# A change to a kernel

A Trainium2 kernel in raw Bass. Each change is traced through the code before it is run; then its result is given, and at the end why.

## The inputs

From the reference program:

~~~python
kernel_name = 'mk_seq_postln_d2_jaxref_r8_9a316b'
~~~

The reference program's inputs, by name, type and shape:

~~~text
L0_attn_x: float32 [16, 256, 128]
L0_attn_q_w: float32 [16, 64, 128]
L0_attn_q_b: float32 [16, 1, 64]
L0_attn_k_w: float32 [16, 64, 128]
L0_attn_k_b: float32 [16, 1, 64]
L0_attn_v_w: float32 [16, 64, 128]
L0_attn_v_b: float32 [16, 1, 64]
L0_attn_l_w: float32 [128, 1024]
L0_attn_l_b: float32 [1, 128]
L0_ffn_gate_w: float32 [64, 128]
L0_ffn_gate_bias: float32 [64]
L0_ffn_Wg: float32 [64, 88, 128]
L0_ffn_Wu: float32 [64, 88, 128]
L0_ffn_Wd: float32 [64, 128, 88]
L0_ffn_Sg: float32 [176, 128]
L0_ffn_Su: float32 [176, 128]
L0_ffn_Sd: float32 [128, 176]
L1_attn_wq: float32 [128, 128]
L1_attn_bq: float32 [128]
L1_attn_wk: float32 [128, 128]
L1_attn_bk: float32 [128]
L1_attn_wv: float32 [128, 128]
L1_attn_bv: float32 [128]
L1_attn_wo: float32 [128, 128]
L1_attn_bo: float32 [128]
L1_attn_rot_cos: float32 [512, 4]
L1_attn_rot_sin: float32 [512, 4]
L1_ffn_CB: float32 [128, 128]
L1_ffn_SCB: float32 [128]
L1_ffn_bias: float32 [128]
~~~

## The kernel

This version passes the check below. Parts that the changes do not touch are left out, as marked.

~~~python
import concourse.bass as bass
from concourse import mybir
from contextlib import ExitStack
FP32 = mybir.dt.float32
F32R = mybir.dt.float32r
ALU = mybir.AluOpType
ACT = mybir.ActivationFunctionType
AX = mybir.AxisListType
P = 128
NB, S, D = 16, 256, 128
TOK = NB * S
NT = TOK // P
# ... lines 13 to 15 left out
NJ = H0 // 2
# ... lines 17 to 30 left out
GRP = 4
W32 = 32
def build(nc, t):
    t_out = t["out"]
    with ExitStack() as ctx:
        def sb(name, shape, dt=FP32, stage=ctx):
            return stage.enter_context(nc.sbuf_tensor(name, shape, dt))
        def sem(name):
            return ctx.enter_context(nc.semaphore(name))
# ... lines 40 to 56 left out
        sb = lambda name, shape, dt=FP32: ctx_sb(name, shape, dt, st_w)
# ... lines 58 to 64 left out
        sb = lambda name, shape, dt=FP32: ctx_sb(name, shape, dt, st_a)
# ... lines 66 to 70 left out
        qb = sb("qb", [P, NJ])
        qb8 = sb("qb8", [P, NJ])
        kb_ = sb("kb", [P, NJ])
# ... lines 74 to 120 left out
        sb = ctx_sb
        st_b = ExitStack()
        sb = lambda name, shape, dt=FP32: ctx_sb(name, shape, dt, st_b)
# ... lines 124 to 129 left out
        h_lo = [sb(f"h_lo{i}", [P, TILE], F32R) for i in range(2)]
        oT = sb("oT", [P, TILE])
        y2 = sb("y2", [P, SUB, D])
        x2s = sb("x2s", [P, SUB, D])
        x2Ts = sb("x2Ts", [P, TILE])
        st_b.close()
        st_w.close()
        sb = ctx_sb
        st_c = ExitStack()
        sb = lambda name, shape, dt=FP32: ctx_sb(name, shape, dt, st_c)
        c_w = [sb(f"c_w{i}", [P, CH, W32]) for i in range(3)]
        c_ws = [sb(f"c_ws{i}", [P, CH, W32]) for i in range(2)]
        c_wt = [sb(f"c_wt{i}", [P, CH, W32]) for i in range(4)]
        c_wr = [sb(f"c_wr{i}", [P, CH, W32]) for i in range(2)]
        c_b = sb("c_b", [P, 3, CH])
        c_bs = sb("c_bs", [P, 2, CH])
        c_bt = sb("c_bt", [P, 4, CH])
        c_br = sb("c_br", [P, 3, CH])
        c_cos = sb("c_cos", [P, W32])
        c_sin = sb("c_sin", [P, W32])
        c_sgn = sb("c_sgn", [P, W32])
        c_sins = sb("c_sins", [P, W32])
        c_cosp = sb("c_cosp", [P, 1])
        c_sinp = sb("c_sinp", [P, 1])
        c_sgnp = sb("c_sgnp", [P, 1])
        c_sinsp = sb("c_sinsp", [P, 1])
        c_spec = sb("c_spec", [P, 3])
        c_low = sb("c_low", [P, 2])
        c_wo = sb("c_wo", [P, D])
        c_bo = sb("c_bo", [P, D])
        c_cb = sb("c_cb", [P, D])
        c_scb = sb("c_scb", [P, D])
        c_scale = sb("c_scale", [P, D])
        c_fb = sb("c_fb", [P, D])
        x_kv = sb("x_kv", [P, 2 * S])
        x_q = sb("x_q", [P, 2 * S])
        qk_st = sb("qk_st", [P, 2, 8, 2, CH, HT])
        v_st = sb("v_st", [P, 8, CH, HT])
# ... lines 168 to 173 stand in the diff
        mx_pad = sb("mx_pad", [P, TB, GRP, W32])
        vt = [sb(f"vt{i}", [P, 4, TB, P]) for i in range(2)]
        pt = [sb(f"pt{i}", [P, GRP, TB, S]) for i in range(2)]
        aT = [sb(f"aT{i}", [P, 4, S]) for i in range(2)]
        den = sb("den", [P, TB, H1])
        an = sb("an", [P, TB, D])
        anT = sb("anT", [P, S])
        xr3 = sb("xr3", [P, TB, D])
        xr3b = sb("xr3b", [P, TB, D])
        y3 = sb("y3", [P, TB, D])
        x3s = sb("x3s", [P, TB, D])
        x3b = sb("x3b", [P, TB, D])
        x3T = sb("x3T", [P, S])
        z0 = sb("z0", [P, TB, D])
        z1 = sb("z1", [P, TB, D])
        res = sb("res", [P, TB, D])
        ln_st = [sb(f"ln_st{i}", [P, TB, 6]) for i in range(2)]
        ln_mv = [sb(f"ln_mv{i}", [P, TB, 2]) for i in range(2)]
        ln_ve = [sb(f"ln_ve{i}", [P, TB]) for i in range(2)]
        ln_rs = [sb(f"ln_rs{i}", [P, TB]) for i in range(2)]
        st_c.close()
        sb = ctx_sb
        ps_qk, ps_s, ps_c, ps_v, ps_o = bank[0], bank[1:5], bank[5], bank[6], bank[7]
        consts = sem("consts")
        const_ready = sem("const_ready")
        zeros_ready = sem("zeros_ready")
        x_all = sem("x_all")
        xv_loaded = sem("xv_loaded")
        xr_loaded = sem("xr_loaded")
        xrl_ready = sem("xrl_ready")
        qb8_ready = sem("qb8_ready")
        v_done = sem("v_done")
        v_ready = sem("v_ready")
        qk_done = sem("qk_done")
        qk_ready = sem("qk_ready")
        s_done = sem("s_done")
        max_ready = sem("max_ready")
# ... lines 211 to 236 left out
        def a_v_part(b, half, kb):
            n = 2 * half + kb
# ... lines 239 to 246 left out
            if kb == 0 and half == 0:
                pe.wait_ge(xv_loaded, 16 * (b + 1))
            nc.tensor.matmul(ps_v[:, :], xv[:, kb * P:(kb + 1) * P], wv[:, half * 512:(half + 1) * 512],
# ... lines 250 to 259 left out
        def a_scores(b, j):
# ... lines 261 to 265 left out
            for h in range(2):
                for kb in range(TB):
                    last = nc.tensor.matmul(ps_s[2 * (j % 2) + h][:, kb * S:(kb + 1) * S],
                                            k_sb[j % 2][:, kb * P:(kb + 1) * P], q_sb[j % 2][:, h, :],
                                            start=True, stop=True)
                last.then_inc(s_done, 1)
        def a_pv(b, j):
# ... lines 273 to 278 left out
            for kb in range(TB):
                for h in range(2):
                    lo = h * P0
                    last = nc.tensor.matmul(ps_c[lo:lo + P0, (j % 2) * S:(j % 2 + 1) * S],
                                            vn_sb[j % 2][:, kb, h, :], e_sb[j % 2][:, h, kb, :],
                                            start=(kb == 0), stop=(kb == TB - 1))
# ... lines 285 to 342 left out
        def a_qk_out(b, j):
            g = 8 * b + j
            nc.scalar.wait_ge(qk_done, g + 1)
            for h in range(2):
                lo = h * P0
                nc.scalar.activation(q_sb[j % 2][lo:lo + P0, h, :], ps_qk[lo:lo + P0, 0:S], ACT.Identity,
                                     bias=qb8[lo:lo + P0, j:j + 1], scale=0.125).then_inc(qk_ready, 1)
            nc.scalar.activation(k_sb[j % 2][:, :], ps_qk[:, S:2 * S], ACT.Identity, bias=kb_[:, j:j + 1],
                                 scale=1.0).then_inc(qk_ready, 1)
        def a_exp(b, j):
            g = 8 * b + j
            for h in range(2):
                nc.scalar.wait_ge(max_ready, 2 * g + h + 1)
                for kb in range(TB):
                    last = nc.scalar.activation(e_sb[j % 2][:, h, kb, :],
                                                ps_s[2 * (j % 2) + h][:, kb * S:(kb + 1) * S], ACT.Exp,
                                                bias=nmax[:, j, kb, h:h + 1], scale=1.0,
                                                accum_out=esum[:, j, kb, h:h + 1])
# ... lines 361 to 400 left out
        def a_v_out(b, half, kb):
            nc.vector.wait_ge(v_done, 4 * b + 2 * half + kb + 1)
# ... lines 403 to 405 left out
            nc.vector.tensor_tensor(v_sb[:, kb, cols], ps_v[:, :], vb[:, cols], ALU.add).then_inc(v_ready, 1)
# ... lines 407 to 606 left out
        def three(out, c, which, hi, lo, start, stop):
            nc.tensor.matmul(out, w_lo[:, c, which, :], hi, start=start, stop=False)
            nc.tensor.matmul(out, w_hi[:, c, which, :], lo, start=False, stop=False)
# ... lines 610 to 792 left out
        def b_load(n, par):
            sp = nc.sync
            if past(n, 0, 1):
                sp.wait_ge(x_lo_ready, n)
            sp.dma_start(xf[:, :], x1T_d[:, bass.ds(n * TILE, TILE)]).then_inc(xf_loaded, 16)
            if not (isinstance(n, int) and n < 2):
                sp.wait_ge(r_done, NCR * (n - 1))
            sp.dma_start(rw_in[par][:, :].bitcast(FP32), rwT_d[:, bass.ds(n * TILE, TILE)]).then_inc(rw_loaded[par], 16)
        def b_load_res(n):
            sp = nc.sync
            if past(n, 0, 1):
                sp.wait_ge(y2_ready, n)
            sp.dma_start(xres[:], x1_d.rearrange("(n p) d -> p n d", p=P)[:, bass.ds(n * SUB, SUB), :]
                         ).then_inc(xres_loaded, 16)
        def b_store(n):
            sp = nc.sync
            sp.wait_ge(x2_ready, SUB * (n + 1))
            sp.dma_start(x2_d.rearrange("(n p) d -> p n d", p=P)[:, bass.ds(n * SUB, SUB), :],
                         x2s[:]).then_inc(x2_stored, 16)
            sp.wait_ge(x2T_ready, n + 1)
            sp.dma_start(x2T_d[:, bass.ds(n * TILE, TILE)], x2Ts[:, :]).then_inc(x2T_stored, 16)
        def b_raw(c):
            if c >= 2:
                nc.sync.wait_ge(lo_ready, c - 1)
            nc.sync.dma_start(w_raw[:, c % 2], t["w_all"][:, c * 3 * P:(c + 1) * 3 * P]
                              .rearrange("p (a m) -> p a m", a=3)).then_inc(raw_loaded[c % 2], 16)
        def b_sp():
            sp = nc.sync
            sp.wait_ge(x1T_stored, 16 * NB)
            sp.wait_ge(x1_stored, 16 * NB)
            sp.wait_ge(rwT_stored, 16 * NB)
            b_load(0, 0)
            for c in range(NC):
                b_raw(c)
                if c == 8:
                    b_load(1, 1)
                    b_load_res(0)
            with sp.Fori(0, NTILE // 2 - 1) as k:
                n = k * 2 + 1
                b_load(n + 1, 0)
                b_load_res(n)
                b_store(n - 1)
                b_load(n + 2, 1)
                b_load_res(n + 1)
                b_store(n)
            b_load_res(NTILE - 1)
            b_store(NTILE - 2)
            b_store(NTILE - 1)
            sp.wait_ge(x2_stored, 16 * NTILE)
            sp.wait_ge(x2T_stored, 16 * NTILE)
        ps_m, ps_x, ps_pv, ps_p, ps_tr, ps_tail = bank[0:2], bank[2:4], bank[4], bank[5], bank[6], bank[7]
        NPAIR = NB // 2
        c_loaded = sem("c_loaded")
        c_prep = sem("c_prep")
        pad_ready = sem("pad_ready")
        x_kv_loaded = sem("x_kv_loaded")
        x_q_loaded = sem("x_q_loaded")
        p_done = sem("p_done")
# ... lines 851 to 856 stand in the diff
        pad_set = sem("pad_set")
        t_done = sem("t_done")
        q_x_ready = sem("q_x_ready")
        x_done = sem("x_done")
        p_exp_ready = sem("p_exp_ready")
        pv_done = sem("pv_done")
        aT_ready = sem("aT_ready")
        atr_done = sem("atr_done")
        den_ready = sem("den_ready")
        an_ready = sem("an_ready")
        anT_done = sem("anT_done")
        anT_ready = sem("anT_ready")
        wo_done = sem("wo_done")
        xr3_loaded = sem("xr3_loaded")
        xr3b_ready = sem("xr3b_ready")
        y3_ready = sem("y3_ready")
        x3_ready = sem("x3_ready")
        x3b_ready = sem("x3b_ready")
        x3T_done = sem("x3T_done")
        x3T_ready = sem("x3T_ready")
        cb_done = sem("cb_done")
        z0_ready = sem("z0_ready")
        z1_ready = sem("z1_ready")
        res_ready = sem("res_ready")
        ln_st_ready = [sem(f"ln_st_ready{i}") for i in range(2)]
        ln_mv_ready = [sem(f"ln_mv_ready{i}") for i in range(2)]
        ln_ve_ready = [sem(f"ln_ve_ready{i}") for i in range(2)]
        ln_rs_ready = [sem(f"ln_rs_ready{i}") for i in range(2)]
        out_stored = sem("out_stored")
        def whole(b):
            return isinstance(b, int)
        USES = [{(0, 0): ("vt", 0, 0), (0, 1): ("vt", 1, 0), (0, 2): ("k", 0, 1), (0, 3): ("k", 1, 1),
                 (1, 0): ("vt", 2, 0), (1, 1): ("vt", 3, 0), (1, 3): ("k", 2, 1), (2, 0): ("k", 3, 1),
                 (2, 2): ("v", 0, 1), (3, 0): ("v", 1, 1)},
                {(0, 1): ("q", 0, 2), (0, 3): ("v", 2, 1), (1, 1): ("v", 3, 1), (1, 3): ("q", 1, 2),
                 (2, 1): ("q", 2, 2), (3, 0): ("q", 3, 2)}]
        START = [("q", i, 1) for i in range(4)] + [("k", i, 1) for i in range(4)] + [("v", i, 1) for i in range(2)]
        def wanted(p, what, ahead):
            return not whole(p) or 0 <= p + ahead < NPAIR
        def use(p, u, k):
            if not whole(p):
                return 16 * (p + 1) + 10 * u + k
            n = 0
            for pp in range(-1, p + 1):
                for uu in range(2):
                    uses = START if (pp, uu) == (-1, 0) else list(USES[uu].values())
                    if (pp, uu) == (p, u):
                        return n + sum(wanted(pp, w, a) for w, _, a in uses[:k])
                    n += sum(wanted(pp, w, a) for w, _, a in uses)
        def c_project(p, what, part, n, ahead):
            pe = nc.tensor
            pe.wait_ge(p_ready, n)
            src = x_q if what == "q" else x_kv
            if what == "q":
                pe.wait_ge(x_q_loaded, 16 * (p + ahead + 1))
            else:
                pe.wait_ge(x_kv_loaded, 16 * (p + ahead + 1))
            w = c_w[2] if what == "v" else c_wr["qk".index(what)]
            xs = src[:, :].rearrange("p (a g i) -> p a g i", a=8, g=GRP)
            for i in range(4):
                for g in range(GRP):
                    last = nc.tensor.matmul(ps_p[W32 * g:W32 * (g + 1), i * P:(i + 1) * P], w[:, 4 * part + i, :],
                                            xs[:, :, g, :], start=True, stop=True, skip_group_check=True)
            last.then_inc(p_done, 1)
        def c_vt(p, part, n):
            nc.tensor.wait_ge(p_ready, n)
            for k in range(4):
                src = v_st[:, 2 * part + k // 2].rearrange("p c i -> p (c i)")
                last = nc.tensor.transpose(ps_p[:, k * P:(k + 1) * P], src[:, (k % 2) * P:(k % 2 + 1) * P],
                                           ident[:, :])
            last.then_inc(p_done, 1)
        def c_m(b, u, j, g):
            pe = nc.tensor
# ... lines 930 to 942 stand in the diff
            pe.wait_ge(pad_set, 2 * (4 * b + j + 1))
            if not (whole(b) and 4 * b + j == 0):
                pe.wait_ge(q_x_ready, 4 * b + j)
            for qb in range(TB):
                last = nc.tensor.transpose(ps_tr[:, qb * P:(qb + 1) * P],
                                           mx_pad[:, qb].rearrange("p g w -> p (g w)"), ident[:, :])
            last.then_inc(t_done, 1)
        def c_x(b, u, j, g):
            pe = nc.tensor
            n = 16 * b + 4 * j + g
            if g == 0:
# ... lines 954 to 964 stand in the diff
            pe.wait_ge(p_exp_ready, 16 * b + 4 * j + 4)
            pe.wait_ge(p_ready, use(p, 0, (2 if j >= 2 else 1) if u == 0 else 6))
            if not (whole(b) and 4 * b + j == 0):
                pe.wait_ge(aT_ready, 4 * b + j)
            for kb in range(TB):
                for g in range(GRP):
                    lo = W32 * g
                    last = nc.tensor.matmul(ps_pv[lo:lo + W32, 0:S], vt[u][:, j, kb, lo:lo + W32],
                                            pt[j % 2][:, g, kb, :], start=(kb == 0), stop=(kb == TB - 1))
            last.then_inc(pv_done, 1)
        def c_atr(t, u, tb):
            pe = nc.tensor
            if tb == 0:
                pe.wait_ge(aT_ready, 4 * t + 4)
                if not (whole(t) and t == 0):
                    pe.wait_ge(z0_ready, t)
            else:
                pe.wait_ge(an_ready, 2 * t + 1)
            for j in range(4):
                last = nc.tensor.transpose(ps_tail[:, j * P:(j + 1) * P], aT[u][:, j, tb * P:(tb + 1) * P],
                                           ident[:, :])
            last.then_inc(atr_done, 1)
        def c_anT(t):
            nc.tensor.wait_ge(an_ready, 2 * t + 2)
            for tb in range(TB):
                last = nc.tensor.transpose(ps_tail[:, tb * P:(tb + 1) * P], an[:, tb, :], ident[:, :])
            last.then_inc(anT_done, 1)
        def c_wo_mm(t):
            nc.tensor.wait_ge(anT_ready, t + 1)
            for tb in range(TB):
                last = nc.tensor.matmul(ps_tail[:, tb * P:(tb + 1) * P], anT[:, tb * P:(tb + 1) * P], c_wo[:, :],
                                        start=True, stop=True)
            last.then_inc(wo_done, 1)
        def c_x3T(t):
            nc.tensor.wait_ge(x3_ready, 2 * t + 2)
            for tb in range(TB):
                last = nc.tensor.transpose(ps_tail[:, tb * P:(tb + 1) * P], x3s[:, tb, :], ident[:, :])
# ... lines 1002 to 1008 left out
        def has(b):
            return not whole(b) or 0 <= b < NB
        def c_pe(b, u, p):
            for j in range(4):
                for g in range(GRP):
                    if has(b + 1):
                        c_m(b + 1, 1 - u, j, g)
                    if has(b):
                        c_x(b, u, j, g)
                    if (j, g) in USES[u]:
                        what, part, ahead = USES[u][j, g]
                        n = use(p, u, list(USES[u]).index((j, g)))
                        if wanted(p, what, ahead):
# ... lines 1022 to 1025 left out
                    if g == 1:
                        if j == 0 and has(b):
                            c_t(b, 3)
                        if j > 0 and has(b + 1):
                            c_t(b + 1, j - 1)
                    if g == 2:
                        if j == 0 and has(b - 1):
                            c_pv(b - 1, 1 - u, p if u else p - 1, 3)
                        if j > 0 and has(b):
                            c_pv(b, u, p, j - 1)
                    if has(b - 1):
# ... lines 1037 to 1062 left out
        def c_vt_out(b, p, part, n):
            act = nc.scalar
            act.wait_ge(p_done, n + 1)
            if part >= 2 and not (whole(b) and b == 0):
# ... lines 1067 to 1069 left out
        def c_exp(b, j, g):
            act = nc.scalar
            act.wait_ge(x_done, 16 * b + 4 * j + g + 1)
            if g == 0 and not (whole(b) and 4 * b + j < 2):
                act.wait_ge(pv_done, 4 * b + j - 1)
            act.activation(pt[j % 2][:, g].rearrange("p k q -> p (k q)"), ps_x[g % 2][:, :], ACT.Exp,
                           scale=float(D1) ** -0.5).then_inc(p_exp_ready, 1)
        def c_aT_out(b, u, j):
            nc.scalar.wait_ge(pv_done, 4 * b + j + 1)
            nc.scalar.copy(aT[u][:, j, :].rearrange("p (i c) -> p c i", c=CH),
                           ps_pv[:, 0:S].rearrange("p (c i) -> p c i", c=CH)).then_inc(aT_ready, 1)
        def c_anT_out(t):
            nc.scalar.wait_ge(anT_done, t + 1)
            nc.scalar.copy(anT[:, :], ps_tail[:, 0:S]).then_inc(anT_ready, 1)
        def c_x3T_out(t):
            nc.scalar.wait_ge(x3T_done, t + 1)
            nc.scalar.copy(x3T[:, :], ps_tail[:, 0:S]).then_inc(x3T_ready, 1)
        def c_act(b, u, p):
            for j in range(4):
                for g in range(GRP):
                    if has(b):
                        c_exp(b, j, g)
                    if (j, g) in USES[u]:
                        what, part, ahead = USES[u][j, g]
                        n = use(p, u, list(USES[u]).index((j, g)))
                        if wanted(p, what, ahead):
                            if what == "vt":
                                c_vt_out(b, p, part, n)
                            else:
                                c_project_out(p, u, what, part, n, ahead)
                    if g == 3:
                        if j == 0 and has(b - 1):
                            c_aT_out(b - 1, 1 - u, 3)
                        if j > 0 and has(b):
                            c_aT_out(b, u, j - 1)
                    if has(b - 1):
                        if (j, g) == (2, 0):
                            c_anT_out(b - 1)
                        if (j, g) == (3, 2):
                            c_x3T_out(b - 1)
        def c_split(b, u, j):
            v = nc.vector
# ... lines 1112 to 1118 stand in the diff
                v.scalar_tensor_tensor(dst[u][:, j, :], qk_hi[j % 2][:, k, :].bitcast(FP32), c_low[:, k:k + 1],
                                       src, ALU.mult, ALU.add).then_inc(split_ready, 1)
        def c_max(b, j, g):
            v = nc.vector
            v.wait_ge(m_done, 16 * b + 4 * j + g + 1)
            v.tensor_reduce(mx[j % 2][:, :, g], ps_m[g % 2][:, :].rearrange("p (t k) -> p t k", t=TB), AX.X,
                            ALU.max).then_inc(mx_ready, 1)
        def c_pad(b, j):
            v = nc.vector
            n = 4 * b + j
            v.wait_ge(mx_ready, 4 * (n + 1))
            v.tensor_copy(mx_hi[:], mx[j % 2][:]).then_inc(mx_hi_ready, 1)
            v.wait_ge(mx_hi_ready, n + 1)
            if not (whole(b) and n == 0):
                v.wait_ge(t_done, n)
            v.tensor_copy(mx_pad[:, :, :, 0:19:18], mx_hi[:].bitcast(FP32).unsqueeze(3)
                          .broadcast_to([P, TB, GRP, 2])).then_inc(pad_set, 1)
            v.tensor_tensor(mx_pad[:, :, :, 9], mx[j % 2][:], mx_hi[:].bitcast(FP32),
                            ALU.subtract).then_inc(pad_set, 1)
        def c_q_x(b, u, j):
            v = nc.vector
            v.wait_ge(t_done, 4 * b + j + 1)
            v.tensor_tensor(q_x[u][:, j, :], ps_tr[:, 0:S], q_m[u][:, j, :].bitcast(FP32),
                            ALU.add).then_inc(q_x_ready, 1)
        def c_an(t, tb):
            v = nc.vector
            v.wait_ge(atr_done, 2 * t + tb + 1)
            heads = ps_tail[:, :].rearrange("p (h w) -> p h w", w=W32)
            v.reciprocal(den[:, tb, :], heads[:, :, 0]).then_inc(den_ready, 1)
            v.wait_ge(den_ready, 2 * t + tb + 1)
            if not (whole(t) and t == 0):
                v.wait_ge(anT_done, t)
            v.tensor_tensor(an[:, tb, :].rearrange("p (h d) -> p h d", d=D1), heads[:, :, 1:1 + D1],
                            den[:, tb, :].unsqueeze(2).broadcast_to([P, H1, D1]), ALU.mult).then_inc(an_ready, 1)
        def c_stats(i, t, y, ready):
            v = nc.vector
            v.wait_ge(ready, t + 1)
            for tb in range(TB):
                v.bn_stats(ln_st[i][:, tb, :], y[:, tb, :]).then_inc(ln_st_ready[i], 1)
            v.wait_ge(ln_st_ready[i], TB * (t + 1))
            own_wait()
            for tb in range(TB):
                v.bn_aggr(ln_mv[i][:, tb, :], ln_st[i][:, tb, :]).then_inc(ln_mv_ready[i], 1)
        def c_norm(i, t, y, dst, done):
            v = nc.vector
            v.wait_ge(ln_rs_ready[i], t + 1)
            for tb in range(TB):
                v.tensor_scalar(dst[:, tb, :], y[:, tb, :], ln_mv[i][:, tb, 0:1], ln_rs[i][:, tb:tb + 1],
                                ALU.subtract, ALU.mult).then_inc(done, 1)
        def c_y3(t):
            v = nc.vector
            v.wait_ge(wo_done, t + 1)
            v.wait_ge(xr3b_ready, t + 1)
            v.tensor_tensor(y3[:], ps_tail[:, 0:S].rearrange("p (t d) -> p t d", t=TB), xr3b[:],
                            ALU.add).then_inc(y3_ready, 1)
        def c_z(t):
            v = nc.vector
            v.wait_ge(cb_done, t + 1)
            v.tensor_tensor(z0[:], ps_tail[:, 0:S].rearrange("p (t d) -> p t d", t=TB),
                            c_scale[:].unsqueeze(1).broadcast_to([P, TB, D]), ALU.mult).then_inc(z0_ready, 1)
            v.wait_ge(z0_ready, t + 1)
            v.wait_ge(x3b_ready, t + 1)
            v.tensor_tensor(z1[:], z0[:], x3b[:], ALU.add).then_inc(z1_ready, 1)
        def c_dve(b, u, p):
            for j in range(4):
                for g in range(GRP):
                    if has(b + 1):
                        c_max(b + 1, j, g)
                    if g == 1:
                        if j == 0 and has(b):
# ... lines 1189 to 1195 stand in the diff
                            c_split(b + 2, u, 0)
                    if g == 3 and has(b + 1):
                        c_pad(b + 1, j)
                    if has(b - 2):
                        if (j, g) == (0, 0):
                            c_z(b - 2)
                        if (j, g) == (0, 1):
                            c_stats(1, b - 2, z1, z1_ready)
                        if (j, g) == (0, 3):
                            if not (whole(b) and b == 2):
                                nc.vector.wait_ge(out_stored, 16 * (b - 2))
                            c_norm(1, b - 2, z1, res, res_ready)
                    if has(b - 1):
                        if (j, g) == (1, 1):
                            c_an(b - 1, 0)
                        if (j, g) == (1, 2):
                            c_an(b - 1, 1)
                        if (j, g) == (2, 1):
                            c_y3(b - 1)
                        if (j, g) == (2, 2):
                            c_stats(0, b - 1, y3, y3_ready)
                        if (j, g) == (3, 0):
                            c_norm(0, b - 1, y3, x3s, x3_ready)
        def c_hi(b, u, j):
            po = nc.gpsimd
            n = 4 * b + j
            po.wait_ge(p_ready, 16 * (b // 2) + 8)
            if not (whole(b) and n < 2):
                po.wait_ge(split_ready, 2 * (n - 1))
            par = (b // 2) % 2
            po.tensor_tensor(qk_hi[j % 2][:].rearrange("p k q -> p (k q)"),
                             qk_st[:, bass.ds(par, 1), 4 * u + j].rearrange("p o k c i -> p (o k c i)"),
                             one[:, 0:1].broadcast_to([P, 2 * S]), ALU.mult).then_inc(hi_ready, 1)
        def c_rs(i, t):
            po = nc.gpsimd
            po.wait_ge(ln_mv_ready[i], TB * (t + 1))
            po.tensor_tensor(ln_ve[i][:, :], ln_mv[i][:, :, 1], eps[:, 0:TB], ALU.add).then_inc(ln_ve_ready[i], 1)
            po.wait_ge(ln_ve_ready[i], t + 1)
            po.tensor_tensor(ln_rs[i][:, :], ln_ve[i][:, :], minus_half[:, 0:TB], ALU.pow).then_inc(ln_rs_ready[i], 1)
        def c_xr3b(t):
            po = nc.gpsimd
            po.wait_ge(xr3_loaded, 16 * (t + 1))
            if not (whole(t) and t == 0):
                po.wait_ge(y3_ready, t)
            po.tensor_tensor(xr3b[:], xr3[:], c_bo[:].unsqueeze(1).broadcast_to([P, TB, D]),
                             ALU.add).then_inc(xr3b_ready, 1)
        def c_x3b(t):
            po = nc.gpsimd
            po.wait_ge(x3_ready, TB * (t + 1))
            if not (whole(t) and t == 0):
                po.wait_ge(z1_ready, t)
            po.tensor_tensor(x3b[:], x3s[:], c_fb[:].unsqueeze(1).broadcast_to([P, TB, D]),
                             ALU.add).then_inc(x3b_ready, 1)
        def c_pool(b, u, p):
            for j in range(4):
                if j == 0 and has(b - 2):
                    c_rs(1, b - 2)
                if j < 3 and has(b + 1):
                    c_hi(b + 1, 1 - u, j + 1)
                if j == 3 and has(b + 2):
                    c_hi(b + 2, u, 0)
                if has(b - 1):
                    if j == 1:
                        c_xr3b(b - 1)
                    if j == 2:
                        c_rs(0, b - 1)
                    if j == 3:
                        c_x3b(b - 1)
        def c_load_kv(p):
            if not (whole(p) and p < 1):
                nc.sync.wait_ge(p_done, use(p - 2, 1, 3))
            nc.sync.dma_start(x_kv[:, :], x2T_d[:, bass.ds(p * 2 * S, 2 * S)]).then_inc(x_kv_loaded, 16)
        def c_load_q(p):
            if not (whole(p) and p < 1):
                nc.sync.wait_ge(p_done, 4 if whole(p) and p == 1 else use(p - 3, 1, 6))
            nc.sync.dma_start(x_q[:, :], x2T_d[:, bass.ds(p * 2 * S, 2 * S)]).then_inc(x_q_loaded, 16)
        def c_load_res(t):
            if not (whole(t) and t == 0):
                nc.sync.wait_ge(xr3b_ready, t)
            nc.sync.dma_start(xr3[:], x2_d.rearrange("(n p) d -> p n d", p=P)[:, bass.ds(t * TB, TB), :]
                              ).then_inc(xr3_loaded, 16)
        def c_store(t):
# ... lines 1278 to 1293 stand in the diff
            for dst, name in loads:
                sp.dma_start(dst[:].rearrange("p c w -> p (c w)"), t[name]).then_inc(c_loaded, 16)
            sp.dma_start(c_b[:].rearrange("p k c -> p (k c)"), t["c_b"]).then_inc(c_loaded, 16)
            sp.dma_start(c_bs[:].rearrange("p k c -> p (k c)"), t["c_bs"]).then_inc(c_loaded, 16)
            for dst, name in [(c_cos, "c_cos"), (c_sin, "c_sin"), (c_sgn, "c_sgn")]:
                sp.dma_start(dst[:, :], t[name].broadcast_to([P, W32])).then_inc(c_loaded, 16)
            for dst, name in [(c_bo, "c_bo"), (c_scb, "c_scb"), (c_fb, "c_fb")]:
                sp.dma_start(dst[:, :], t[name].broadcast_to([P, D])).then_inc(c_loaded, 16)
            for dst, name in [(c_cosp, "c_cosp"), (c_sinp, "c_sinp"), (c_sgnp, "c_sgnp"), (c_spec, "c_spec"),
                              (c_low, "c_low"), (c_wo, "c_wo"), (c_cb, "c_cb")]:
                sp.dma_start(dst[:, :], t[name]).then_inc(c_loaded, 16)
            return len(loads) + 2 + 3 + 3 + 7
        def c_prepare():
# ... lines 1307 to 1313 stand in the diff
            v.wait_ge(c_prep, 3)
            wide = lambda a: a[:].unsqueeze(1).broadcast_to([P, CH, W32])
            for k in range(2):
                v.tensor_tensor(c_wt[2 * k][:], c_w[k][:], wide(c_cos), ALU.mult).then_inc(c_prep, 1)
                v.tensor_tensor(c_wt[2 * k + 1][:], c_ws[k][:], wide(c_sins), ALU.mult).then_inc(c_prep, 1)
                v.tensor_scalar(c_bt[:, 2 * k], c_b[:, k], c_cosp[:, 0:1], None, ALU.mult).then_inc(c_prep, 1)
                v.tensor_scalar(c_bt[:, 2 * k + 1], c_bs[:, k], c_sinsp[:, 0:1], None, ALU.mult).then_inc(c_prep, 1)
            v.wait_ge(c_prep, 11)
            for k in range(2):
                v.tensor_tensor(c_wr[k][:], c_wt[2 * k][:], c_wt[2 * k + 1][:], ALU.add).then_inc(c_prep, 1)
# ... lines 1324 to 1329 stand in the diff
            body(0, 0, 0)
            body(1, 1, 0)
            with eng.Fori(1, NPAIR - 2) as p:
                body(p * 2, 0, p)
                body(p * 2 + 1, 1, p)
            for p in range(NPAIR - 2, NPAIR + 1):
                for u in range(2):
                    body(2 * p + u, u, p)
        @block.sync
        def _(sp):
            a_consts = [(wv, t["wvT"]), (wq, t["wqT"]), (wk, t["wkT"]), (qb, t["qbT"]), (kb_, t["kbT"]),
                        (vb, t["vb"].broadcast_to([P, H0 * P0])), (lb, t["lb"].broadcast_to([P, D])),
                        (gate_b, t["gate_b"].broadcast_to([P, E])), (gate_w, t["gate_wT"]),
                        (tri, t["tri"].unsqueeze(0).broadcast_to([P, NG, NG])), (ident, t["ident"]),
                        (lw, t["lwT"].rearrange("(j p) d -> p j d", p=P))]
            sp.dma_start(xv[:, :], t["xT"][:, 0:S]).then_inc(xv_loaded, 16)
            for dst, src in a_consts:
                sp.dma_start(dst[:], src).then_inc(consts, 16)
            sp.dma_start(xT[:, :], t["xT"]).then_inc(x_all, 16)
            x_t = t["x"].rearrange("(n p) d -> p n d", p=P)
            sp.dma_start(xr[:], x_t[:, 0:TB, :]).then_inc(xr_loaded, 16)
            a_sp_batch(0, True, True, False)
            a_sp_batch(1, False, True, False)
            with sp.Fori(2, NB - 1) as b:
                a_sp_batch(b, False, False, False)
            a_sp_batch(NB - 1, False, False, True)
            a_store_x1(NB - 1)
            a_store_rwT(NB - 2)
            a_store_rwT(NB - 1)
            b_sp()
            sp.wait_ge(x2_stored, 16 * NTILE)
            sp.wait_ge(x2T_stored, 16 * NTILE)
            c_sp_consts()
# ... lines 1363 to 1368 stand in the diff
        def _(pe):
            pe.wait_ge(consts, 16 * 12)
            pe.wait_ge(x_all, 16)
            pe.wait_ge(zeros_ready, 4)
            a_v_part(0, 0, 0)
            a_qk(0, 0)
            a_v_part(0, 0, 1)
            a_qk(0, 1)
            a_scores(0, 0)
            a_pe_batch(0, True, True, False)
            a_pe_batch(1, False, True, False)
            with pe.Fori(2, NB - 1) as b:
                a_pe_batch(b, False, False, False)
            a_pe_batch(NB - 1, False, False, True)
            a_pv(NB - 1, NJ - 1)
            a_out(NB - 1)
            a_x1T(NB - 1)
            a_logits(NB - 1, 4 * NB)
            a_rwT(NB - 2, 4 * NB, NB)
            a_rwT(NB - 1, 4 * NB, NB)
            pe.wait_ge(rwT_ready, NB)
            pe.wait_ge(w_hi_loaded, 32)
            b_pe_tile(0, 0, True)
            with pe.Fori(0, NTILE // 2 - 1) as k:
                n = k * 2 + 1
                b_pe_tile(n, 1, False)
                b_pe_tile(n + 1, 0, False)
            b_pe_tile(NTILE - 1, 1, False)
            b_down(NTILE - 1, NC - 2)
            b_down(NTILE - 1, NC - 1)
            b_oT(NTILE - 1)
            b_x2T(NTILE - 1)
            pe.wait_ge(c_prep, C_PREP)
            pe.wait_ge(x2T_ready, NTILE)
            for n, (what, part, ahead) in enumerate(START):
                c_project(-1, what, part, n, ahead)
            c_loop(pe, c_pe)
        @block.scalar
        def _(act):
            act.wait_ge(consts, 16 * 12)
            act.mul(qb8[:, :], qb[:, :], 0.125).then_inc(qb8_ready, 1)
# ... lines 1410 to 1438 left out
        def _(dve):
            for q in q_sb:
                for h in range(2):
                    lo = (1 - h) * P0
                    dve.memset(q[lo:lo + P0, h, :], 0.0).then_inc(zeros_ready, 1)
# ... lines 1444 to 1464 left out
            dve.wait_ge(w_hi_loaded, 32)
            b_lo(0)
            b_lo(1)
            b_dve_tile(0, True)
            with dve.Fori(0, NTILE // 2 - 1) as k:
                n = k * 2 + 1
                b_dve_tile(n, False)
                b_dve_tile(n + 1, False)
            b_dve_tile(NTILE - 1, False)
            b_y(NTILE - 1)
            b_stats(NTILE - 1)
            b_mv(NTILE - 1)
            b_norm(NTILE - 1, range(SUB))
            c_prepare()
            c_split(0, 0, 0)
            c_loop(dve, c_dve)
        @block.gpsimd
        def _(pool):
            pool.memset(minus_half[:, :], -0.5).then_inc(const_ready, 1)
            pool.memset(eps[:, :], EPS).then_inc(const_ready, 1)
            pool.memset(one[:, :], 1.0).then_inc(const_ready, 1)
            pool.wait_ge(const_ready, 3)
            pool.wait_ge(consts, 16 * 12)
            a_pool_batch(0, True, True, False)
            pool.dma_start(w_hi[:], t["w_all"].rearrange("p (c a m) -> p c a m", a=3, m=P)).then_inc(w_hi_loaded, 16)
            pool.dma_start(select[:], t["select"].rearrange("p (c m) -> p c m", m=P)).then_inc(w_hi_loaded, 16)
            a_pool_batch(1, False, True, False)
            with pool.Fori(2, NB - 1) as b:
                a_pool_batch(b, False, False, False)
            a_pool_batch(NB - 1, False, False, True)
            a_rstd(NB - 1)
            pool.wait_ge(rwT_stored, 16 * NB)
            b_x_lo(0, 0)
            b_pool_tile(0, 0, True, False)
            with pool.Fori(0, NTILE // 2 - 1) as k:
                n = k * 2 + 1
                b_pool_tile(n, 1, False, False)
                b_pool_tile(n + 1, 0, False, False)
            b_pool_tile(NTILE - 1, 1, False, True)
            b_rstd(NTILE - 1)
            c_hi(0, 0, 0)
            c_loop(pool, c_pool)
def blocks(routed, shared):
    import numpy as np
    pad = np.zeros((NC * P - FF, D), np.float32)
    return np.concatenate([routed.reshape(E * I, D), shared, pad]).reshape(NC, P, D)
def chunked(w, times):
    import numpy as np
    out = np.zeros((P, CH, W32), np.float32)
    for k in range(times):
        out[:, :, 9 * k + 1:9 * k + 9] = w.T.reshape(D, CH, D1)
    return out.reshape(P, CH * W32)
def chunked_bias(b, times):
    import numpy as np
    out = np.zeros((GRP, W32, CH), np.float32)
    for k in range(times):
        out[:, 9 * k + 1:9 * k + 9, :] = b.reshape(CH, D1).T
    return out.reshape(P, CH)
def tripled(v8):
    import numpy as np
    out = np.zeros(W32, np.float32)
    for k in range(3):
        out[9 * k + 1:9 * k + 9] = v8
    return out
def partner(a):
    return a.reshape(a.shape[0] // 2, 2, -1)[:, ::-1].reshape(a.shape)
def layout(v):
    import numpy as np
    x = v["L0_attn_x"].reshape(TOK, D)
    heads = lambda w: w.reshape(H0 * P0, D).T
    gate = blocks(v["L0_ffn_Wg"], v["L0_ffn_Sg"]).transpose(2, 0, 1)
    up = blocks(v["L0_ffn_Wu"], v["L0_ffn_Su"]).transpose(2, 0, 1)
    down = blocks(v["L0_ffn_Wd"].transpose(0, 2, 1), v["L0_ffn_Sd"].T).transpose(1, 0, 2)
    belongs = (np.arange(E * I)[None] // I == np.arange(E)[:, None]).astype(np.float32)
    wq, wk, wv, bq, bk, bv = (v["L1_attn_" + n] for n in ("wq", "wk", "wv", "bq", "bk", "bv"))
    cos = tripled(np.repeat(v["L1_attn_rot_cos"][S], 2))
    sin = tripled(np.repeat(v["L1_attn_rot_sin"][S], 2))
    sign = tripled(np.tile(np.float32([-1, 1]), D1 // 2))
    spec = np.zeros((GRP, W32, 3), np.float32)
    spec[:, 0:19:9, 1] = -1
    spec[:, 0, 2] = 1
    low = np.zeros((GRP, W32, 2), np.float32)
    low[:, 9:18, 0] = -1
    low[:, 18:27, 1] = -1
    return dict(
# ... lines 1550 to 1560 left out
        c_cosp=np.tile(cos, GRP)[:, None], c_sinp=np.tile(sin, GRP)[:, None], c_sgnp=np.tile(sign, GRP)[:, None],
# ... lines 1562 to 1575 left out
~~~

## The check

Each version is built for the chip and then run in the instruction-level simulator with its race detector on. The run must end, and the outputs must be finite and agree with the reference within bounds. A version can fail by a data race, a semaphore race, a deadlock, NaN or inf, wrong values, a read of memory that it has not written, or a refusal by the build. The simulator fills memory that was never written with NaN and refuses most reads of bytes that still belong to an earlier tile.

## Change 1, to the kernel above

~~~diff
--- before.py
+++ after.py
@@ -168,6 +168,7 @@
         qk_hi = [sb(f"qk_hi{i}", [P, 2, S], F32R) for i in range(2)]
         q_m = [sb(f"q_m{i}", [P, 4, S], F32R) for i in range(2)]
         k_m = [sb(f"k_m{i}", [P, 4, S], F32R) for i in range(2)]
+        k_alone = [sb(f"k_alone{i}", [P, 4, GRP, S], F32R) for i in range(2)]
         q_x = [sb(f"q_x{i}", [P, 4, S], F32R) for i in range(2)]
         mx = [sb(f"mx{i}", [P, TB, GRP]) for i in range(2)]
         mx_hi = sb("mx_hi", [P, TB, GRP], F32R)
@@ -851,6 +852,8 @@
         p_ready = sem("p_ready")
         hi_ready = sem("hi_ready")
         split_ready = sem("split_ready")
+        alone_zeroed = sem("alone_zeroed")
+        k_alone_ready = [sem(f"k_alone_ready{j}") for j in range(4)]
         m_done = sem("m_done")
         mx_ready = sem("mx_ready")
         mx_hi_ready = sem("mx_hi_ready")
@@ -930,13 +933,13 @@
             n = 16 * b + 4 * j + g
             if g == 0:
                 pe.wait_ge(split_ready, 2 * (4 * b + j + 1))
+                pe.wait_ge(k_alone_ready[j], 16 * GRP * (b + 1))
             if not (whole(b) and n < 2):
                 pe.wait_ge(mx_ready, n - 1)
-            lo = W32 * g
             for qb in range(TB):
                 last = nc.tensor.matmul(ps_m[g % 2][:, qb * S:(qb + 1) * S],
-                                        q_m[u][lo:lo + W32, j, qb * P:(qb + 1) * P],
-                                        k_m[u][lo:lo + W32, j, :], start=True, stop=True)
+                                        q_m[u][:, j, qb * P:(qb + 1) * P], k_alone[u][:, j, g, :],
+                                        start=True, stop=True)
             last.then_inc(m_done, 1)
         def c_t(b, j):
             pe = nc.tensor
@@ -954,11 +957,10 @@
                 pe.wait_ge(q_x_ready, 4 * b + j + 1)
             if not (whole(b) and n < 2):
                 pe.wait_ge(p_exp_ready, n - 1)
-            lo = W32 * g
             for kb in range(TB):
                 last = nc.tensor.matmul(ps_x[g % 2][:, kb * S:(kb + 1) * S],
-                                        k_m[u][lo:lo + W32, j, kb * P:(kb + 1) * P],
-                                        q_x[u][lo:lo + W32, j, :], start=True, stop=True)
+                                        k_alone[u][:, j, g, kb * P:(kb + 1) * P], q_x[u][:, j, :],
+                                        start=True, stop=True)
             last.then_inc(x_done, 1)
         def c_pv(b, u, p, j):
             pe = nc.tensor
@@ -1112,7 +1114,8 @@
             n = 4 * b + j
             v.wait_ge(hi_ready, n + 1)
             if not (whole(b) and b < 2):
-                v.wait_ge(x_done, 16 * (b - 2) + 4 * j + 4)
+                v.wait_ge(m_done, 16 * (b - 2) + 4 * j + 4)
+                v.wait_ge(k_alone_ready[j], 16 * GRP * (b - 1))
             par = (b // 2) % 2
             for k, dst in ((0, q_m), (1, k_m)):
                 src = qk_st[:, bass.ds(par, 1), 4 * u + j, k].rearrange("p o c i -> p (o c i)")
@@ -1189,7 +1192,7 @@
                             c_q_x(b, u, 3)
                         if j > 0 and has(b + 1):
                             c_q_x(b + 1, 1 - u, j - 1)
-                    if g == 2:
+                    if g == 0:
                         if j < 3 and has(b + 1):
                             c_split(b + 1, 1 - u, j + 1)
                         if j == 3 and has(b + 2):
@@ -1278,16 +1281,31 @@
             nc.sync.wait_ge(res_ready, TB * (t + 1))
             nc.sync.dma_start(t_out.rearrange("(n p) d -> p n d", p=P)[:, bass.ds(t * TB, TB), :],
                               res[:]).then_inc(out_stored, 16)
+        def c_k_alone(b, u, j):
+            nc.sync.wait_ge(split_ready, 2 * (4 * b + j + 1))
+            if not (whole(b) and b < 2):
+                nc.sync.wait_ge(x_done, 16 * (b - 2) + 4 * j + 4)
+            for g in range(GRP):
+                lo = W32 * g
+                nc.sync.dma_start(k_alone[u][lo:lo + W32, j, g, :].bitcast(FP32),
+                                  k_m[u][lo:lo + W32, j, :].bitcast(FP32)).then_inc(k_alone_ready[j], 16)
         def c_sp(b, u, p):
+            if has(b + 1):
+                c_k_alone(b + 1, 1 - u, 1)
             if has(b - 1):
                 c_load_res(b - 1)
             if u == 0 and wanted(p, "q", 2):
                 c_load_q(p + 2)
+            if has(b + 1):
+                c_k_alone(b + 1, 1 - u, 2)
             if has(b - 2):
                 c_store(b - 2)
-            if u == 1:
-                if wanted(p, "v", 2):
-                    c_load_kv(p + 2)
+            if u == 1 and wanted(p, "v", 2):
+                c_load_kv(p + 2)
+            if has(b + 1):
+                c_k_alone(b + 1, 1 - u, 3)
+            if has(b + 2):
+                c_k_alone(b + 2, u, 0)
         def c_sp_consts():
             sp = nc.sync
             loads = [(c_w[0], "c_wq"), (c_w[1], "c_wk"), (c_w[2], "c_wv"), (c_ws[0], "c_wqs"), (c_ws[1], "c_wks")]
@@ -1307,7 +1325,6 @@
             v = nc.vector
             v.wait_ge(c_loaded, 16 * 20)
             v.memset(mx_pad[:], 0.0).then_inc(pad_ready, 1)
-            n = 0
             v.tensor_tensor(c_sins[:], c_sin[:], c_sgn[:], ALU.mult).then_inc(c_prep, 1)
             v.tensor_tensor(c_sinsp[:], c_sinp[:], c_sgnp[:], ALU.mult).then_inc(c_prep, 1)
             v.tensor_scalar(c_scale[:], c_scb[:], 1.0 / 127.0, None, ALU.mult).then_inc(c_prep, 1)
@@ -1324,6 +1341,8 @@
                 v.scalar_tensor_tensor(c_br[:, k], c_bt[:, 2 * k], c_spec[:, k:k + 1], c_bt[:, 2 * k + 1],
                                        ALU.add, ALU.add).then_inc(c_prep, 1)
             v.tensor_scalar(c_br[:, 2], c_b[:, 2], c_spec[:, 2:3], None, ALU.add).then_inc(c_prep, 1)
+            for k in k_alone:
+                v.memset(k[:].bitcast(FP32), 0.0).then_inc(alone_zeroed, 1)
         C_PREP = 16
         def c_loop(eng, body):
             body(-1, 1, -1)
@@ -1363,6 +1382,8 @@
             c_load_q(0)
             c_load_kv(0)
             c_load_q(1)
+            sp.wait_ge(alone_zeroed, 2)
+            c_k_alone(0, 0, 0)
             c_loop(sp, c_sp)
             sp.wait_ge(out_stored, 16 * NB)
         @block.tensor
~~~

### Trace

1. Hunks in order.
 - (a) Adds `k_alone`, two F32R tiles [P, 4, GRP, S].
 - (b) Adds semaphores `alone_zeroed` and `k_alone_ready[0..3]`.
 - (c) `c_m`: adds a wait on `k_alone_ready[j]`; operands become full-partition `q_m` and `k_alone`, into `ps_m`.
 - (d) `c_x`: stationary becomes `k_alone`, moving becomes full `q_x`, into `ps_x`.
 - (e) `c_split`: the wait on `x_done` is replaced by waits on `m_done` and `k_alone_ready[j]`.
 - (f) `c_dve`: the `c_split` calls move from g == 2 to g == 0.
 - (g) SP gains `c_k_alone`, called in four places of `c_sp`.
 - (h) `c_prepare` drops an unused `n = 0` and gains two memsets of `k_alone`.
 - (i) The SP block waits `alone_zeroed` 2 and calls `c_k_alone(0, 0, 0)`.

2. Hunk (a), space. Each tile is 4*4*256*4 = 16384 bytes per partition, 32 KiB for both. Stage C as printed, taking CH = 16, HT = 16, D1 = 8: weights 11*2048 = 22528, small constants about 1.3 KB, six [P, D] tiles 3072, `x_kv` and `x_q` 4096, `qk_st` 32768, `v_st` 8192, `qk_hi` 4096, `q_m`, `k_m`, `q_x` 24576, `k_alone` 32768, `mx_pad` 1024, `vt` 8192, `pt` 16384, `aT` 8192, the rest about 11.5 KB. That is about 175 KiB against the roughly 208 KiB usable per partition that the Trainium skill gives in its SBUF page. The permanent tiles are partly in left-out lines, so the total cannot be formed. There is some 33 KiB of room for them, and no refusal is shown.

3. Hunks (c) and (d), values. Does a 128-row contraction give the 32-row product? `k_alone[u][:, j, g, :]` holds `k_m` rows lo:lo+32 and zeros elsewhere. The zeros come from `v.memset(k[:].bitcast(FP32), 0.0)`, and each DMA writes only rows `lo:lo + W32` of slice g, so the zeros survive every batch. `q_m[u][:, j, :]` is written on all partitions by `c_split`, and `q_x` by `c_q_x`, so the added products are finite times zero. Output is 2*256 = 512 fp32, one bank. Values agree.

4. First write of `k_alone`. SP runs `sp.wait_ge(alone_zeroed, 2)` before `c_k_alone(0, 0, 0)`, and all later copies follow in SP issue. PE reads after `k_alone_ready[j]` reaches 64, which implies both memsets. Closed.

5. Semaphore `k_alone_ready[j]`: can batch b+1's increments meet batch b's wait of 64*(b+1)? Copies of (b+1, j) wait for `split_ready` 2*(4(b+1)+j+1). For j >= 1, DVE reaches that split only after `c_max(b + 1, j - 1, 0)`, whose `m_done` lies behind PE's `c_m(b, ..., j, 0)`, which has already passed its wait. For j = 0 the split at (3, 0) of the previous body follows `c_max(b, 3, 0)`, also later than `c_m(b, .., 0, 0)`. The four copies of one batch are awaited as a full sum of 64. The counts are not mixed.

6. Hunk (e), reuse. `k_m[u]` for b is overwritten after `k_alone_ready[j]` >= 64*(b-1), so batches 0..b-2 have been copied. `q_m` is overwritten after `m_done` 16*(b-2)+4j+4. Its other reader, `c_q_x(b-2)`, has completed too: `c_t` waits `q_x_ready` and DVE waits later `t_done` values. `k_alone[u]` is overwritten after `x_done` of (b-2, j). No unordered pair remains.

7. SP order in body b: copies (b+1, 1), `c_load_res`, `c_load_q`, copies (b+1, 2), `c_store`, `c_load_kv`, copies (b+1, 3), copies (b+2, 0). In body -1, `c_load_kv(1)` waits `p_done` for the third use of u = 1, which PE reaches at (1, 1), needing only the copies for j = 0 and 1. These were issued earlier. `c_store(b-2)` waits for `res_ready` from DVE (0, 3), before DVE needs j = 3. SP itself is not the blocker.

8. Hunk (f), the moved split. What does `c_split` wait on, and who supplies it? `v.wait_ge(hi_ready, n + 1)`, incremented only by Pool's `c_hi`. Pool in body b at j = 0 runs in this order:
 - `if j == 0 and has(b - 2): c_rs(1, b - 2)`
 - `if j < 3 and has(b + 1): c_hi(b + 1, 1 - u, j + 1)`
 `c_rs(1, b-2)` begins with `po.wait_ge(ln_mv_ready[1], TB * (t + 1))`, with t = b-2. That semaphore is raised by `c_stats(1, b - 2, z1, z1_ready)`, which DVE issues at (j, g) == (0, 1).

9. Running DVE for the first bodies.
 - Body -1: at (0, 0) `c_max(0, 0, 0)`, then `c_split(0, 0, 1)`. `has(-3)` is false, so Pool goes straight to `c_hi(0, 0, 1)`. It proceeds.
 - Body 0: `has(-2)` is false; Pool issues `c_hi(1, 1, 1)`. It proceeds.
 - Body 1: `has(-1)` is false; Pool issues `c_hi(2, 0, 1)`. It proceeds.
 - Body 2 is the first trip of the loop, p = 1, where b is a register value and `has` returns True.
   - DVE at (0, 0): `c_max(3, 0, 0)`, then at g == 0 `c_split(3, 1, 1)` with n = 13, waiting `hi_ready` >= 14. `c_z(0)` stands after it, and `c_stats(1, 0, ...)` only at (0, 1).
   - Pool at j = 0: `c_rs(1, 0)` waits `ln_mv_ready[1]` >= 2, which is still 0. `c_hi(3, 1, 1)`, the fourteenth increment of `hi_ready`, stands behind it.

10. Can anything break this cycle? `hi_ready` after body 1: one from the prologue and four per body for bodies -1, 0, 1, so 13. The fourteenth is the blocked one. `ln_mv_ready[1]` is a stage C semaphore whose printed incrementer is `c_stats` on DVE alone, called with i = 1 only from `c_dve` at (0, 1). Both engines carry out waits in program order. At g == 2 the split came after (0, 1), so the statistics had gone out first; at g == 0 it does not. DVE waits for Pool and Pool for DVE.

11. The other three positions of the move. The split for j+1 = 2 at (1, 0) needs `c_hi(b+1, .., 2)`, first in Pool's j = 1. For 3 at (2, 0), `c_hi` precedes `c_rs(0, b-1)`. At (3, 0), `c_hi(b+2, u, 0)` follows `c_rs(0, b-1)`, whose statistics left DVE at (2, 2). Only the j = 0 position closes a cycle.

12. Weighing. Bodies -1 to 1 show no race or unwritten read in the printed lines. In body 2, DVE holds at `hi_ready` >= 14 and Pool at `ln_mv_ready[1]` >= 2 on every schedule; PE and SP then starve for the split of (3, 1). The forecast is a hang in stage C, with the space of step 2 as the small remaining doubt about an earlier refusal.

Verdict before the run: it deadlocks (chance of passing: 3 in 100).

### Result

The version deadlocked.

~~~text
DeadlockException: Deadlock detected!
simulate(): machine quiescent with 12 timeline(s) still parked — deadlock:
  Core 0: PL waits for DVE, DVE waits for PL.
  The program has branches, so an instruction said to be still to come may never run.
  Core 0: PL is stuck at I-15361 (TensorTensor, kernel.py:1235): ln_mv_ready1 (Sem214) is 0 and must be >= 2. DVE I-13398 (BNStatsAggregate, kernel.py:1164) would add 1, but comes 17 instructions after I-15817, where DVE is stuck; 15 more instructions would add to it.
  Core 0: DVE is stuck at I-15817 (FusedRegOps, just before kernel.py:1122): hi_ready (Sem177) is 13 and must be >= 14. PL I-15378 (TensorTensor, kernel.py:1229) would add 1, but comes 5 instructions after I-15361, where PL is stuck; 18 more instructions would add to it.
  Core 0: PE is stuck at I-5803 (Matmult, kernel.py:940): mx_ready (Sem185) is 49 and must be >= 50. DVE I-13340 (TensorReduce, kernel.py:1127) adds 1 on each pass of its loop, and 
~~~

## Trying a fix

Steps 8 to 10 found this: `ln_mv_ready1` is 0 of 2 on Pool, `hi_ready` 13 of 14 on DVE. The repair must put `c_hi(b + 1, 1 - u, 1)` ahead of `c_rs(1, b - 2)` on Pool, which keeps the early split. The message is cut after PE's wait.

~~~diff
--- before.py
+++ after.py
@@ -1252,8 +1252,8 @@
         def c_pool(b, u, p):
             for j in range(4):
+                if j < 3 and has(b + 1):
+                    c_hi(b + 1, 1 - u, j + 1)
                 if j == 0 and has(b - 2):
                     c_rs(1, b - 2)
-                if j < 3 and has(b + 1):
-                    c_hi(b + 1, 1 - u, j + 1)
                 if j == 3 and has(b + 2):
                     c_hi(b + 2, u, 0)
~~~

At j = 0, `c_hi` needs only projections and the split of (b, 3), both from earlier bodies, so DVE passes its split and reaches `c_stats(1, b - 2, ...)`, which frees `c_rs`. Semaphore totals and space stay the same, and `qk_hi` keeps its `split_ready` guard. The risk left is a race that the hang hid, in the steady state of `k_alone` or in left-out projection waits; the printed waits appear to cover the reuse. Chance of passing: 87 in 100.

The patched version passed the check.

The run confirms that the swapped order on Pool ends the hang, and, in the simulator only, since the patched version was not run on a chip, that no race or wrong value was hidden behind it. The patch cures the fault and keeps the early split and the `k_alone` copies. It adds no wait; it gives up only that `c_rs(1, b - 2)` may issue before that `c_hi`. The word "must" in the try is too strong. By the printed order, putting only the split for j = 0 back at g == 2, behind `c_stats(1, b - 2, ...)`, would break the cycle too, but it would take back the early split at that position; that version was not run.

## Why change 1 failed

The rule comes from the code: each engine meets its waits in program order, so a call may move ahead of a producer only if nothing that feeds its own wait depends on that producer. Before the change, DVE issued the statistics of batch b - 2 ahead of the split, which made Pool's order harmless.

A chip (not run) would hang too: the debugging page of the Trainium skill lists an unsatisfiable set of semaphore waits among the causes.

The trace in hindsight. The forecast was right. Steps 8 to 10 decided it, and the message repeats their counts. Step 12 has one false detail: PE does not starve for the split of (3, 1). It stops earlier, at `c_m` of (3, 0, 3), which needs the increment of `c_max(3, 0, 1)` that DVE issues after the blocked split. Of the two engines named there, only SP's next copies wait for that split. The total in step 2 rests on left-out values; the build went through, which settles that doubt. Step 11 rightly left only the j = 0 position in a cycle: the patched version changes Pool's order there alone and passes. Steps 5 and 6, on `k_alone_ready` and buffer reuse, were borne out as far as body 2 by the failing run, and the patched version's full run found nothing against them.

To carry over. When a call that waits on another engine is moved earlier in a software-pipelined loop, list what that engine does before the awaited increment. Check that none of it waits, directly or through a third engine, on something the moving engine now issues later. Do this for each set of true `has(...)` guards; here the first body in which all of them are true shows the cycle.
